# A change to a kernel

A Trainium2 kernel in Tile. Each change is traced through the code before it is run; then its result is given, and at the end why.

## The inputs

The reference program's inputs, by name, type and shape:

~~~text
x: float32 [32, 128, 512]
cond_1024: float32 [32, 512]
L0_cond_ln_g: float32 [512]
L0_cond_ln_b: float32 [512]
L0_cond_Wg: float32 [512, 512]
L0_cond_bg: float32 [512]
L0_cond_Wb: float32 [512, 512]
L0_cond_bb: float32 [512]
L0_cond_Wqkv: float32 [1536, 512]
L0_cond_bqkv: float32 [1536]
L0_cond_Wp: float32 [512, 512]
L0_cond_bp: float32 [512]
L0_cond_W1: float32 [2048, 512]
L0_cond_b1: float32 [2048]
L0_cond_W2: float32 [512, 2048]
L0_cond_b2: float32 [512]
L1_cond_norm1_w: float32 [512]
L1_cond_film1_w: float32 [512, 1024]
L1_cond_film1_b: float32 [1024]
L1_cond_q_w: float32 [512, 512]
L1_cond_q_b: float32 [512]
L1_cond_k_w: float32 [512, 512]
L1_cond_k_b: float32 [512]
L1_cond_v_w: float32 [512, 512]
L1_cond_v_b: float32 [512]
L1_cond_proj_w: float32 [512, 512]
L1_cond_proj_b: float32 [512]
L1_cond_norm2_w: float32 [512]
L1_cond_film2_w: float32 [512, 1024]
L1_cond_film2_b: float32 [1024]
L1_cond_mlp_w1: float32 [512, 2048]
L1_cond_mlp_b1: float32 [2048]
L1_cond_mlp_w2: float32 [2048, 512]
L1_cond_mlp_b2: float32 [512]
~~~

## The kernel

This version passes the check below.

~~~python
from contextlib import ExitStack
import concourse.bass as bass
import concourse.tile as tile
from concourse import mybir
from concourse.bass import ts
from concourse.masks import make_identity
from concourse._compat import with_exitstack
FP = mybir.dt.float32
FR = mybir.dt.float32r
HP = mybir.dt.float16
BF = mybir.dt.bfloat16
AF = mybir.ActivationFunctionType
ALU = mybir.AluOpType
AX = mybir.AxisListType
B, N, D = 32, 128, 512
P = 128
KC = D // P
HEADS, HD = 16, 32
F = 4 * D
FC = F // P
G = 4
NG = B // G
EPS_LN = 1e-5
EPS_RMS = 1e-6
ISD = float(D) ** -0.5
C_BQ0, C_BK0, C_BV0, C_BQ1, C_BK1, C_BV1, C_B1 = range(0, 28, 4)
NCOLS = C_B1 + FC
(R_BG, R_LNG, R_LNB, R_BB, R_SC1, R_SH1, R_N1, R_SC2, R_SH2, R_N2,
 R_BP0, R_BP1, R_B2) = range(13)
PARTS = ((0, 0), (0, 1), (1, 0))
@with_exitstack
def cond_seq_kernel(ctx: ExitStack, tc, x, condT, wcond, w0, w1, wm1, wm2, cols, rows, out):
    nc = tc.nc
    ctx.enter_context(nc.allow_non_contiguous_dma(reason="broadcast rows"))
    const = ctx.enter_context(tc.tile_pool(name="const", bufs=1))
    big = ctx.enter_context(tc.tile_pool(name="big", bufs=18))
    vp = ctx.enter_context(tc.tile_pool(name="vp", bufs=5))
    dp = ctx.enter_context(tc.tile_pool(name="dp", bufs=5))
    pp = ctx.enter_context(tc.tile_pool(name="pp", bufs=8))
    lp = ctx.enter_context(tc.tile_pool(name="lp", bufs=7))
    sm = ctx.enter_context(tc.tile_pool(name="sm", bufs=4))
    dram = ctx.enter_context(tc.tile_pool(name="dram", bufs=1, space=bass.MemoryType.DRAM))
    ps_mm = ctx.enter_context(tc.tile_pool(name="ps_mm", bufs=2, space=bass.MemoryType.PSUM))
    ps_s = ctx.enter_context(tc.tile_pool(name="ps_s", bufs=2, space=bass.MemoryType.PSUM))
    ps_e = ctx.enter_context(tc.tile_pool(name="ps_e", bufs=4, space=bass.MemoryType.PSUM))
    def mm_tile(name):
        return ps_mm.tile([P, D], FP, tag="mm", name=name)
    def s_tile(name):
        return ps_s.tile([P, D], FP, tag="s", name=name)
    def e_bank(name):
        return ps_e.tile([P, D], FP, tag="e", name=name)
    def w_tile(name, dt=FR, shape=(P, KC, D)):
        return big.tile(list(shape), dt, tag="w", name=name)
    def d_tile(name, dt=FR, shape=(P, 2, D)):
        return dp.tile(list(shape), dt, tag="d", name=name)
    def p_tile(name, dt=FP, shape=(P, D)):
        return pp.tile(list(shape), dt, tag="p", name=name)
    def l_tile(name):
        return lp.tile([P, D], FP, tag="l", name=name)
    def r_tile(name):
        return const.tile([P, D], FP, tag="row", bufs=3, name=name)
    def chunks(t, n=KC):
        return t.rearrange("p (c f) -> p c f", c=n)
    def load(t, src):
        nc.sync.dma_start(out=t, in_=src)
        return t
    def row_of(r, n=P, make=p_tile):
        t = make(f"row{r}")
        load(t[:n], rows[r].partition_broadcast(n))
        return t
    ident = const.tile([P, P], FP, name="ident")
    make_identity(nc, ident)
    neghalf = const.tile([P, 1], FP, name="neghalf")
    nc.gpsimd.memset(neghalf, -0.5)
    col = load(const.tile([P, NCOLS], FP, name="col"), cols)
    cT = load(const.tile([P, KC, B], FP, name="cT"), condT)
    def colb(name, o):
        t = p_tile(name, shape=(P, KC, P))
        nc.vector.tensor_copy(t, col[:, o : o + KC, None].to_broadcast([P, KC, P]))
        return t
    def split_sb(pair, sl, src):
        hi, lo = (t[sl] for t in pair)
        nc.vector.tensor_copy(hi, src)
        nc.gpsimd.tensor_tensor(lo, src, hi.bitcast(FP), ALU.subtract)
    def split_ps(pair, sl, ps):
        hi, lo = (t[sl] for t in pair)
        nc.scalar.copy(hi, ps)
        nc.vector.tensor_tensor(lo, ps, hi.bitcast(FP), ALU.subtract)
    def w_pair(name):
        return w_tile(f"{name}h"), w_tile(f"{name}l")
    def d_pair(name):
        t = d_tile(name)
        return t[:, 0], t[:, 1]
    def load_split(name, src):
        pair = w_pair(name)
        for k in range(KC):
            st = load(p_tile(f"{name}s{k}"), src[:, k])
            split_sb(pair, (slice(None), k), st)
        return pair
    def sub(pair, *sl):
        return tuple(t[(slice(None), *sl)] for t in pair)
    def mm3(make, terms, done=None):
        calls = [(a[pa], b[pb]) for a, b in terms for pa, pb in PARTS]
        n = len(calls)
        st = {}
        def call(j):
            if j == 0:
                st["ps"] = make()
            nc.tensor.matmul(st["ps"], *calls[j], start=(j == 0), stop=(j == n - 1))
            if j == n - 1 and done:
                done(st["ps"])
        return [lambda j=j: call(j) for j in range(n)]
    def run(*streams):
        order = sorted(
            ((j + 0.5) / len(s), i, j) for i, s in enumerate(streams) for j in range(len(s))
        )
        for _, i, j in order:
            streams[i][j]()
    mod = [dram.tile([B, D], FP, name=f"mod{j}") for j in range(6)]
    def cond_product(j):
        wc = load(w_tile(f"wc{j}", FP), wcond[:, j])
        ps = mm_tile(f"psc{j}")
        for k in range(KC):
            nc.tensor.matmul(ps[:B], cT[:, k, :], wc[:, k, :], start=(k == 0), stop=(k == KC - 1))
        return ps[:B]
    def cond_l0():
        g = p_tile("cg")[:B]
        a = p_tile("ca")[:B]
        b = p_tile("cb")[:B]
        ps = cond_product(0)
        nc.vector.tensor_tensor(g, ps, row_of(R_BG, B)[:B], ALU.add)
        nc.vector.tensor_tensor(a, g, row_of(R_LNG, B)[:B], ALU.mult)
        nc.sync.dma_start(out=mod[0], in_=a)
        nc.vector.tensor_tensor(g, g, row_of(R_LNB, B)[:B], ALU.mult)
        nc.vector.tensor_tensor(g, g, row_of(R_BB, B)[:B], ALU.add)
        ps = cond_product(1)
        nc.vector.tensor_tensor(b, ps, g, ALU.add)
        nc.sync.dma_start(out=mod[1], in_=b)
    def cond_scale(i, r_sc, r_n):
        a = p_tile(f"ca{i}")[:B]
        ps = cond_product(2 + 2 * i)
        nc.vector.scalar_tensor_tensor(a, ps, 1.0, row_of(r_sc, B)[:B], ALU.add, ALU.add)
        nc.vector.tensor_tensor(a, a, row_of(r_n, B)[:B], ALU.mult)
        nc.sync.dma_start(out=mod[2 + 2 * i], in_=a)
    def cond_shift(i, r_sh):
        b = p_tile(f"cb{i}")[:B]
        ps = cond_product(3 + 2 * i)
        nc.vector.tensor_tensor(b, ps, row_of(r_sh, B)[:B], ALU.add)
        nc.sync.dma_start(out=mod[3 + 2 * i], in_=b)
    def mod_tile(j, b):
        return load(l_tile(f"mod{j}_{b}"), mod[j][b].partition_broadcast(P))
    xs = [[x[ts(b, P), :] for b in range(B)]]
    for n in range(2):
        xs.append([dram.tile([P, D], FP, name=f"xs{n}_{b}") for b in range(B)])
    def load_x(layer, b, tag="x"):
        return load(l_tile(f"{tag}{layer}_{b}"), xs[layer][b])
    def stats_of(name, t, kind):
        st = sm.tile([P, 6], FP, tag="st", name=f"st{name}")
        nc.vector.bn_stats(st, t)
        mv = sm.tile([P, 2], FP, tag="mv", name=f"mv{name}")
        nc.vector.bn_aggr(mv, st)
        v = sm.tile([P, 1], FP, tag="v", name=f"v{name}")
        if kind == "ln":
            nc.vector.tensor_scalar(v, mv[:, 1:2], EPS_LN, None, ALU.add)
        else:
            nc.vector.scalar_tensor_tensor(
                v, mv[:, 0:1], mv[:, 0:1], mv[:, 1:2], ALU.mult, ALU.add
            )
            nc.vector.tensor_scalar(v, v, EPS_RMS, None, ALU.add)
        r = sm.tile([P, 1], FP, tag="r", name=f"r{name}")
        nc.gpsimd.tensor_tensor(r, v, neghalf, ALU.pow)
        return mv[:, 0:1], r
    hs = {}
    def prep(layer, b):
        g, i = divmod(b, G)
        name = f"n{layer}_{b}"
        if i == 0:
            hs[layer, g] = (
                w_pair(name),
                w_tile(f"{name}f", FP) if layer == 1 else None,
                sm.tile([P, G], FP, tag="us", name=f"us{name}") if layer == 1 else None,
            )
        pair, full, us = hs[layer, g]
        X = load_x(layer, b)
        m, r = stats_of(name, X, "rms" if layer else "ln")
        sc, sh = mod_tile(2 * layer, b), mod_tile(2 * layer + 1, b)
        h = p_tile(f"h{name}")
        if layer == 0:
            nc.vector.scalar_tensor_tensor(h, X, m, sc, ALU.subtract, ALU.mult)
            nc.vector.scalar_tensor_tensor(h, h, r, sh, ALU.mult, ALU.add)
        else:
            nc.vector.scalar_tensor_tensor(h, X, r, sc, ALU.mult, ALU.mult)
            nc.vector.tensor_tensor(h, h, sh, ALU.add)
        if layer == 1:
            nc.vector.scalar_tensor_tensor(
                X, h, 1.0, wu, ALU.mult, ALU.mult, accum_out=us[:, i : i + 1]
            )
        def rest():
            ps = s_tile(f"pst{name}")
            for c in range(KC):
                nc.tensor.transpose(ps[:, ts(c, P)], h[:, ts(c, P)], ident)
            split_ps(pair, (slice(None), slice(None), ts(i, P)), chunks(ps))
            if layer == 1:
                nc.scalar.copy(full[:, :, ts(i, P)], chunks(ps))
        return rest
    row0 = r_tile("row0")
    wu = r_tile("wu")
    W0 = {}
    qk, vs, es, os_ = {}, {}, {}, {}
    def l0_row():
        bvb = colb("bvb0", C_BV0)
        pair = d_pair("bvb0s")
        split_sb(pair, (slice(None),), bvb.rearrange("p c f -> p (c f)"))
        bp = row_of(R_BP0)
        def done(ps):
            nc.vector.scalar_tensor_tensor(row0, ps, ISD, bp, ALU.mult, ALU.add)
        run(mm3(
            lambda: mm_tile("psrow0"),
            [(sub(pair, ts(k, P)), sub(W0["p"], k)) for k in range(KC)],
            done,
        ))
    def values0(b):
        g, i = divmod(b, G)
        hT = hs[0, g][0]
        def done(ps):
            v = vp.tile([P, HEADS, 3, HD], BF, tag="v", name=f"v{b}")
            psv = ps.rearrange("p (h d) -> p h d", h=HEADS)
            nc.scalar.copy(v[:, :, 0], psv)
            r = p_tile(f"vr{b}")
            rv = r.rearrange("p (h d) -> p h d", h=HEADS)
            nc.vector.tensor_tensor(rv, psv, v[:, :, 0], ALU.subtract)
            nc.scalar.copy(v[:, :, 1], rv)
            nc.gpsimd.tensor_tensor(v[:, :, 2], rv, v[:, :, 1], ALU.subtract)
            vs[b] = v
        return mm3(
            lambda: mm_tile(f"psv{b}"),
            [(sub(hT, k, ts(i, P)), sub(W0["v"], k)) for k in range(KC)],
            done,
        )
    def qk0(s):
        g, c = divmod(s, KC)
        hT = hs[0, g][0]
        qk[s] = d_tile(f"qk{s}", FP)
        calls = []
        for a, (nm, bias) in enumerate((("q", C_BQ0), ("k", C_BK0))):
            def done(ps, a=a, bias=bias):
                nc.scalar.activation(
                    qk[s][:, a], ps, AF.Identity, bias=col[:, bias + c : bias + c + 1], scale=1.0
                )
            calls += mm3(
                lambda nm=nm: mm_tile(f"ps{nm}{s}"),
                [(sub(W0[nm], k, ts(c, P)), sub(hT, k)) for k in range(KC)],
                done,
            )
        return calls
    def energies(s):
        banks = [e_bank(f"pse{s}_{r}") for r in range(4)]
        es[s] = banks
        q, k = qk[s][:, 0], qk[s][:, 1]
        def call(i, r):
            nc.tensor.matmul(
                banks[r][:, ts(i, P)],
                q[32 * r : 32 * r + 32, ts(i, P)],
                k[32 * r : 32 * r + 32, ts(i, P)],
                start=True, stop=True,
            )
        return [lambda i=i, r=r: call(i, r) for i in range(G) for r in range(4)]
    def softmax0(s):
        banks = es[s]
        total = sm.tile([P, 4, G], FP, tag="total", name=f"total{s}")
        eT = w_tile(f"eT{s}", HP, (P, 4, 2 * G, P))
        for r in range(4):
            nm = sm.tile([P, G], FP, tag="nm", name=f"nm{s}_{r}", bufs=8)
            nc.vector.tensor_reduce(nm, chunks(banks[r]), AX.X, ALU.max, negate=True)
            e = p_tile(f"e{s}_{r}")
            for i in range(G):
                nc.scalar.activation(
                    e[:, ts(i, P)], banks[r][:, ts(i, P)], AF.Exp,
                    bias=nm[:, i : i + 1], scale=1.0, accum_out=total[:, r, i : i + 1],
                )
            e2 = p_tile(f"e2{s}_{r}", HP, (P, 2, D))
            nc.vector.tensor_copy(e2[:, 0], e)
            nc.gpsimd.tensor_tensor(e2[:, 1], e, e2[:, 0], ALU.subtract)
            nc.sync.dma_start_transpose(out=eT[:, r], in_=e2.rearrange("p a f -> p (a f)"))
        inv = sm.tile([P, 4, G], FP, tag="inv", name=f"inv{s}")
        nc.vector.reciprocal(inv, total)
        nc.vector.tensor_scalar(inv, inv, ISD, None, ALU.mult)
        es[s] = eT, inv
    def heads_out(s):
        g, c = divmod(s, KC)
        eT, inv = es.pop(s)
        if c == 0:
            os_[g] = w_tile(f"o{g}", FP)
        o = os_[g]
        for i in range(G):
            name = f"{s}_{i}"
            ps = s_tile(f"pso{name}")
            for r in range(4):
                v = vs[g * G + i][:, 4 * c + r].rearrange("p a d -> p (a d)")
                for a in range(2):
                    nc.tensor.matmul(
                        ps[:, ts(r, 3 * HD)], eT[:, r, a * G + i], v,
                        start=(a == 0), stop=(a == 1),
                    )
            t = sm.tile([P, 4, HD], FP, tag="ot", name=f"ot{name}", bufs=2)
            nc.vector.tensor_reduce(
                t, ps[:, : 4 * 3 * HD].rearrange("p (r a d) -> p r d a", r=4, a=3), AX.X, ALU.add
            )
            nc.gpsimd.tensor_tensor(
                o[:, i, ts(c, P)].rearrange("p (r d) -> p r d", r=4), t,
                inv[:, :, i : i + 1].to_broadcast([P, 4, HD]), ALU.mult,
            )
    def l0_turn(b):
        g, i = divmod(b, G)
        o = os_[g]
        ps = s_tile(f"psot{b}")
        for c in range(KC):
            nc.tensor.transpose(ps[:, ts(c, P)], o[:, i, ts(c, P)], ident)
        oT = d_pair(f"oT{b}")
        split_ps(oT, (slice(None),), ps)
        return oT
    def l0_end(b, oT):
        X = load_x(0, b, "xe")
        sc, sh = mod_tile(0, b), mod_tile(1, b)
        nc.gpsimd.tensor_tensor(X, X, row0, ALU.add)
        def done(ps):
            nc.vector.tensor_tensor(X, ps, X, ALU.add)
            m, r = stats_of(f"e{b}", X, "ln")
            t = p_tile(f"te{b}")
            nc.vector.scalar_tensor_tensor(t, X, m, sc, ALU.subtract, ALU.mult)
            nc.gpsimd.tensor_tensor(X, X, sh, ALU.add)
            nc.vector.scalar_tensor_tensor(X, t, r, X, ALU.mult, ALU.add)
            nc.sync.dma_start(out=xs[1][b], in_=X)
        return mm3(
            lambda: mm_tile(f"psp{b}"),
            [(sub(oT, ts(k, P)), sub(W0["p"], k)) for k in range(KC)],
            done,
        )
    cq = const.tile([P, KC], FP, name="cq")
    W1 = {}
    def l1_wu():
        wqT = load(w_tile("wu_w", FP), w1[:, 0])
        bb = colb("bwu", C_BK1)
        ps = mm_tile("pswu")
        for k in range(KC):
            nc.tensor.matmul(ps, bb[:, k], wqT[:, k], start=(k == 0), stop=(k == KC - 1))
        nc.vector.tensor_copy(wu, ps)
    def l1_product(nm, ja, jb, extra):
        a = load(w_tile(f"w1r{ja}", FP), w1[:, ja])
        bb = load(w_tile(f"w1r{jb}", FP), w1[:, jb])
        pair = w_pair(f"w1{nm}")
        for c in range(KC):
            ps = mm_tile(f"ps{nm}{c}")
            for k in range(KC):
                nc.tensor.matmul(
                    ps, a[:, k, ts(c, P)], bb[:, k], start=(k == 0), stop=(k == KC - 1)
                )
            split_ps(pair, (slice(None), c), ps)
        W1[nm] = pair
        extra(bb)
    def l1_cq(wkT):
        ps = mm_tile("pscq")
        for c in range(KC):
            for k in range(KC):
                nc.tensor.matmul(
                    ps[:, c : c + 1], wkT[:, k, ts(c, P)], col[:, C_BQ1 + k : C_BQ1 + k + 1],
                    start=(k == 0), stop=(k == KC - 1),
                )
        nc.vector.tensor_copy(cq, ps[:, :KC])
    def l1_row(wp):
        bb = colb("brow1", C_BV1)
        ps = mm_tile("psrow1")
        for k in range(KC):
            nc.tensor.matmul(ps, bb[:, k], wp[:, k], start=(k == 0), stop=(k == KC - 1))
        W1["row"] = r_tile("row1")
        nc.vector.tensor_tensor(W1["row"], ps, row_of(R_BP1), ALU.add)
    Ts, V1, S1 = {}, {}, {}
    def keys1(g):
        hT = hs[1, g][0]
        Ts[g] = w_tile(f"T{g}", FP)
        calls = []
        for c in range(KC):
            def done(ps, c=c):
                nc.scalar.activation(
                    Ts[g][:, c], ps, AF.Identity, bias=cq[:, c : c + 1], scale=1.0
                )
            calls += mm3(
                lambda c=c: mm_tile(f"psT{g}_{c}"),
                [(sub(W1["m"], k, ts(c, P)), sub(hT, k)) for k in range(KC)],
                done,
            )
        return calls
    def values1(g):
        hT = hs[1, g][0]
        V1[g] = w_pair(f"V{g}")
        calls = []
        for i in range(G):
            calls += mm3(
                lambda i=i: mm_tile(f"psV{g}_{i}"),
                [(sub(hT, k, ts(i, P)), sub(W1["vp"], k)) for k in range(KC)],
                lambda ps, i=i: split_ps(V1[g], (slice(None), i), ps),
            )
        return calls
    def scores1(g):
        full = hs[1, g][1]
        ps = e_bank(f"pss{g}")
        S1[g] = ps
        def call(i, c):
            nc.tensor.matmul(
                ps[:, ts(i, P)], Ts[g][:, c, ts(i, P)], full[:, c, ts(i, P)],
                start=(c == 0), stop=(c == KC - 1),
            )
        return [lambda i=i, c=c: call(i, c) for i in range(G) for c in range(KC)]
    def softmax1(g):
        ps, us = S1[g], hs[1, g][2]
        nm = sm.tile([P, G], FP, tag="nm", name=f"nm1_{g}", bufs=8)
        nc.vector.tensor_reduce(nm, chunks(ps), AX.X, ALU.max)
        nc.vector.tensor_tensor(nm, nm, us, ALU.add)
        nc.vector.tensor_tensor(nm, us, nm, ALU.subtract)
        nc.vector.tensor_scalar(nm, nm, ISD, None, ALU.mult)
        total = sm.tile([P, G], FP, tag="total", name=f"total1_{g}")
        e = p_tile(f"e1_{g}")
        for i in range(G):
            nc.scalar.activation(
                e[:, ts(i, P)], ps[:, ts(i, P)], AF.Exp,
                bias=nm[:, i : i + 1], scale=ISD, accum_out=total[:, i : i + 1],
            )
        inv = sm.tile([P, G], FP, tag="inv", name=f"inv1_{g}")
        nc.vector.reciprocal(inv, total)
        nc.vector.tensor_tensor(
            chunks(e), chunks(e), inv[:, :, None].to_broadcast([P, G, P]), ALU.mult
        )
        S1[g] = e
    def turn1(g):
        e = S1[g]
        pst = s_tile(f"psaT{g}")
        for i in range(G):
            nc.tensor.transpose(pst[:, ts(i, P)], e[:, ts(i, P)], ident)
        aT = d_pair(f"aT{g}")
        split_ps(aT, (slice(None),), pst)
        S1[g] = aT
    def out1(g, i):
        b = g * G + i
        X = load_x(1, b, "xe")
        nc.gpsimd.tensor_tensor(X, X, W1["row"], ALU.add)
        def done(ps):
            nc.vector.tensor_tensor(X, ps, X, ALU.add)
            nc.sync.dma_start(out=xs[2][b], in_=X)
        run(mm3(
            lambda: e_bank(f"pso1_{b}"),
            [(sub(S1[g], ts(i, P)), sub(V1[g], i))],
            done,
        ))
    def layer2(g, wa, wb, row2, between):
        hT = hs[2, g][0]
        def hidden(f):
            ps = mm_tile(f"psh{g}_{f}")
            run(mm3(
                lambda: ps,
                [(sub(wa[f // 4], k, ts(f % 4, P)), sub(hT, k)) for k in range(KC)],
            ))
            u = p_tile(f"u{g}_{f}")
            nc.scalar.activation(u, ps, AF.Gelu, bias=col[:, C_B1 + f : C_B1 + f + 1], scale=1.0)
            pair = d_pair(f"u{g}_{f}s")
            split_sb(pair, (slice(None),), u)
            return pair
        us = [hidden(0), hidden(1)]
        accs = [e_bank(f"acc{g}_{i}") for i in range(G)]
        for f in range(FC):
            if f + 2 < FC:
                us.append(hidden(f + 2))
            elif f + 2 == FC:
                between()
            for i in range(G):
                for j, (pa, pb) in enumerate(PARTS):
                    nc.tensor.matmul(
                        accs[i], us[f][pa][:, ts(i, P)], wb[f // 4][pb][:, f % 4, :],
                        start=(f == 0 and j == 0), stop=(f == FC - 1 and j == len(PARTS) - 1),
                    )
        for i in range(G):
            b = g * G + i
            X = load_x(2, b, "xe")
            nc.gpsimd.tensor_tensor(X, X, row2, ALU.add)
            nc.vector.tensor_tensor(X, accs[i], X, ALU.add)
            nc.sync.dma_start(out=out[ts(b, P), :], in_=X)
    STEPS = KC * NG
    cond_l0()
    rests = [prep(0, i) for i in range(2)]
    W0["q"] = load_split("w0q", w0[:, 0])
    for i in range(2, G):
        rests.append(prep(0, i))
    W0["k"] = load_split("w0k", w0[:, 1])
    for rest in rests:
        rest()
    W0["v"] = load_split("w0v", w0[:, 2])
    run(qk0(0))
    prep(0, G)()
    W0["p"] = load_split("w0p", w0[:, 3])
    extras = {
        1: l0_row,
        4: l1_wu,
        5: lambda: cond_scale(0, R_SC1, R_N1),
        6: lambda: cond_shift(0, R_SH1),
        7: lambda: cond_scale(1, R_SC2, R_N2),
        8: lambda: cond_shift(1, R_SH2),
    }
    for s in range(STEPS):
        g, c = divmod(s, KC)
        b = s + G + 1
        rest = prep(0, b) if b < B else prep(1, b - B)
        if s + 1 < STEPS:
            run(energies(s), qk0(s + 1))
        else:
            run(energies(s))
        softmax0(s)
        rest()
        if c == 0:
            if g:
                heads_out(s - 1)
            run(values0(g * G))
            run(values0(g * G + 1))
        elif c == 1:
            run(values0(g * G + 2))
            run(values0(g * G + 3))
            heads_out(s - 1)
        else:
            if g:
                for j in range(2):
                    bb = (g - 1) * G + 2 * (c - 2) + j
                    run(l0_end(bb, l0_turn(bb)))
            heads_out(s - 1)
        if s in extras:
            extras[s]()
    l1_product("m", 0, 1, l1_cq)
    heads_out(STEPS - 1)
    l1_product("vp", 2, 3, l1_row)
    for i in range(G):
        bb = (NG - 1) * G + i
        run(l0_end(bb, l0_turn(bb)))
    wa = []
    for g in range(NG):
        if g == 0:
            run(keys1(0))
            run(values1(0))
        run(scores1(g))
        softmax1(g)
        if g + 1 < NG:
            for i in range(G):
                b = (g + 1) * G + i + 1
                if b < B:
                    prep(1, b)()
            run(keys1(g + 1))
        turn1(g)
        if g + 1 < NG:
            run(values1(g + 1))
        for i in range(G):
            out1(g, i)
    for i in range(G):
        prep(2, i)()
    wa = [load_split(f"w2a{q}", wm1[:, q]) for q in range(4)]
    row2 = load(r_tile("row2"), rows[R_B2].partition_broadcast(P))
    wb = [load_split(f"w2b{q}", wm2[:, q]) for q in range(4)]
    for g in range(NG):
        def between(g=g):
            if g + 1 < NG:
                for i in range(G):
                    prep(2, (g + 1) * G + i)()
        layer2(g, wa, wb, row2, between)
def kernel(**inputs):
    import numpy as np
    import concourse.bacc as bacc
    from concourse.bass_utils import run_bass_kernel_spmd
    a = {k: np.asarray(v) for k, v in inputs.items()}
    def by_parts(*ws):
        w = np.concatenate(ws, axis=1)
        k, m = w.shape
        return w.reshape(k // P, P, m // D, D).transpose(1, 2, 0, 3)
    def chunked(v):
        return v.reshape(-1, P).T
    wqkv = a["L0_cond_Wqkv"].reshape(D, 3, D)
    bqkv = a["L0_cond_bqkv"].reshape(D, 3)
    f1b, f2b = a["L1_cond_film1_b"], a["L1_cond_film2_b"]
    cols = np.concatenate(
        [
            chunked(v)
            for v in (
                bqkv[:, 0], bqkv[:, 1], bqkv[:, 2],
                a["L1_cond_q_b"], a["L1_cond_k_b"], a["L1_cond_v_b"], a["L1_cond_mlp_b1"],
            )
        ],
        axis=1,
    )
    rows = np.stack(
        [
            a["L0_cond_bg"], a["L0_cond_ln_g"], a["L0_cond_ln_b"], a["L0_cond_bb"],
            f1b[:D], f1b[D:], a["L1_cond_norm1_w"], f2b[:D], f2b[D:], a["L1_cond_norm2_w"],
            a["L0_cond_bp"], a["L1_cond_proj_b"], a["L1_cond_mlp_b2"],
        ]
    )
    feeds = {
        "x": a["x"].reshape(B * N, D),
        "condT": a["cond_1024"].reshape(B, KC, P).transpose(2, 1, 0),
        "wcond": by_parts(
            a["L0_cond_Wg"].T, a["L0_cond_Wb"].T, a["L1_cond_film1_w"], a["L1_cond_film2_w"]
        ),
        "w0": by_parts(wqkv[:, 0].T, wqkv[:, 1].T, wqkv[:, 2].T, a["L0_cond_Wp"].T),
        "w1": by_parts(
            a["L1_cond_q_w"].T, a["L1_cond_k_w"].T, a["L1_cond_v_w"].T, a["L1_cond_proj_w"]
        ),
        "wm1": by_parts(a["L1_cond_mlp_w1"]),
        "wm2": a["L1_cond_mlp_w2"].reshape(4, KC, P, D).transpose(2, 0, 1, 3),
        "cols": cols,
        "rows": rows,
    }
    nc = bacc.Bacc("TRN2", target_bir_lowering=False, num_devices=1, dynamic_dma_scratch_size=4096)
    arrays, args = {}, []
    for name, v in feeds.items():
        v = np.ascontiguousarray(v)
        arrays[f"in_{name}"] = v
        args.append(
            nc.dram_tensor(
                f"in_{name}", v.shape, mybir.dt.from_np(v.dtype), kind="ExternalInput"
            ).ap()
        )
    args.append(nc.dram_tensor("out_dram", (B * N, D), FP, kind="ExternalOutput").ap())
    with tile.TileContext(nc) as tc:
        cond_seq_kernel(tc, *args)
    r = run_bass_kernel_spmd(nc, [arrays], core_ids=[0])
    return r.results[0]["out_dram"].reshape(B, N, D)
~~~

## The check

Each version is built for the chip and then run in the instruction-level simulator with its race detector on. The run must end, and the outputs must be finite and agree with the reference within bounds. A version can fail by a data race, a semaphore race, a deadlock, NaN or inf, wrong values, a read of memory that it has not written, or a refusal by the build. The simulator fills memory that was never written with NaN and refuses most reads of bytes that still belong to an earlier tile. Tile gives a tile its slot at its first write; tiles of one tag take their slots in the order in which the code first writes them, while other ready work may be reordered; a deadlock over slots is found when the kernel is built.

## Change 1, to the kernel above

~~~diff
--- before.py
+++ after.py
@@ -33,8 +33,7 @@
     nc = tc.nc
     ctx.enter_context(nc.allow_non_contiguous_dma(reason="broadcast rows"))
     const = ctx.enter_context(tc.tile_pool(name="const", bufs=1))
-    big = ctx.enter_context(tc.tile_pool(name="big", bufs=18))
-    vp = ctx.enter_context(tc.tile_pool(name="vp", bufs=5))
+    big = ctx.enter_context(tc.tile_pool(name="big", bufs=20))
     dp = ctx.enter_context(tc.tile_pool(name="dp", bufs=5))
     pp = ctx.enter_context(tc.tile_pool(name="pp", bufs=8))
     lp = ctx.enter_context(tc.tile_pool(name="lp", bufs=7))
@@ -118,10 +117,10 @@
             streams[i][j]()
     mod = [dram.tile([B, D], FP, name=f"mod{j}") for j in range(6)]
     def cond_product(j):
-        wc = load(w_tile(f"wc{j}", FP), wcond[:, j])
         ps = mm_tile(f"psc{j}")
         for k in range(KC):
-            nc.tensor.matmul(ps[:B], cT[:, k, :], wc[:, k, :], start=(k == 0), stop=(k == KC - 1))
+            wc = load(p_tile(f"wc{j}_{k}"), wcond[:, j, k])
+            nc.tensor.matmul(ps[:B], cT[:, k, :], wc, start=(k == 0), stop=(k == KC - 1))
         return ps[:B]
     def cond_l0():
         g = p_tile("cg")[:B]
@@ -223,7 +222,9 @@
         g, i = divmod(b, G)
         hT = hs[0, g][0]
         def done(ps):
-            v = vp.tile([P, HEADS, 3, HD], BF, tag="v", name=f"v{b}")
+            if b % 2 == 0:
+                vs[b] = w_tile(f"v{b}", BF, (P, 2, HEADS, 3, HD))
+            v = vs[b // 2 * 2][:, b % 2]
             psv = ps.rearrange("p (h d) -> p h d", h=HEADS)
             nc.scalar.copy(v[:, :, 0], psv)
             r = p_tile(f"vr{b}")
@@ -231,7 +232,6 @@
             nc.vector.tensor_tensor(rv, psv, v[:, :, 0], ALU.subtract)
             nc.scalar.copy(v[:, :, 1], rv)
             nc.gpsimd.tensor_tensor(v[:, :, 2], rv, v[:, :, 1], ALU.subtract)
-            vs[b] = v
         return mm3(
             lambda: mm_tile(f"psv{b}"),
             [(sub(hT, k, ts(i, P)), sub(W0["v"], k)) for k in range(KC)],
@@ -292,17 +292,19 @@
         if c == 0:
             os_[g] = w_tile(f"o{g}", FP)
         o = os_[g]
-        for i in range(G):
-            name = f"{s}_{i}"
-            ps = s_tile(f"pso{name}")
-            for r in range(4):
-                v = vs[g * G + i][:, 4 * c + r].rearrange("p a d -> p (a d)")
-                for a in range(2):
-                    nc.tensor.matmul(
-                        ps[:, ts(r, 3 * HD)], eT[:, r, a * G + i], v,
-                        start=(a == 0), stop=(a == 1),
-                    )
-            t = sm.tile([P, 4, HD], FP, tag="ot", name=f"ot{name}", bufs=2)
+        st = {}
+        def call(i, r, j):
+            if r == 0 and j == 0:
+                st[i] = s_tile(f"pso{s}_{i}")
+            ps = st[i]
+            b = g * G + i
+            v = vs[b // 2 * 2][:, b % 2, 4 * c + r].rearrange("p a d -> p (a d)")
+            nc.tensor.matmul(
+                ps[:, ts(r, 3 * HD)], eT[:, r, j * G + i], v, start=(j == 0), stop=(j == 1)
+            )
+            if r < 3 or j == 0:
+                return
+            t = sm.tile([P, 4, HD], FP, tag="ot", name=f"ot{s}_{i}", bufs=2)
             nc.vector.tensor_reduce(
                 t, ps[:, : 4 * 3 * HD].rearrange("p (r a d) -> p r d a", r=4, a=3), AX.X, ALU.add
             )
@@ -310,6 +312,10 @@
                 o[:, i, ts(c, P)].rearrange("p (r d) -> p r d", r=4), t,
                 inv[:, :, i : i + 1].to_broadcast([P, 4, HD]), ALU.mult,
             )
+        return [
+            lambda i=i, r=r, j=j: call(i, r, j)
+            for i in range(G) for r in range(4) for j in range(2)
+        ]
     def l0_turn(b):
         g, i = divmod(b, G)
         o = os_[g]
@@ -339,11 +345,11 @@
     cq = const.tile([P, KC], FP, name="cq")
     W1 = {}
     def l1_wu():
-        wqT = load(w_tile("wu_w", FP), w1[:, 0])
         bb = colb("bwu", C_BK1)
         ps = mm_tile("pswu")
         for k in range(KC):
-            nc.tensor.matmul(ps, bb[:, k], wqT[:, k], start=(k == 0), stop=(k == KC - 1))
+            wq = load(p_tile(f"wu_w{k}"), w1[:, 0, k])
+            nc.tensor.matmul(ps, bb[:, k], wq, start=(k == 0), stop=(k == KC - 1))
         nc.vector.tensor_copy(wu, ps)
     def l1_product(nm, ja, jb, extra):
         a = load(w_tile(f"w1r{ja}", FP), w1[:, ja])
@@ -384,22 +390,27 @@
                 nc.scalar.activation(
                     Ts[g][:, c], ps, AF.Identity, bias=cq[:, c : c + 1], scale=1.0
                 )
-            calls += mm3(
+            calls.append(mm3(
                 lambda c=c: mm_tile(f"psT{g}_{c}"),
                 [(sub(W1["m"], k, ts(c, P)), sub(hT, k)) for k in range(KC)],
                 done,
-            )
+            ))
         return calls
     def values1(g):
         hT = hs[1, g][0]
-        V1[g] = w_pair(f"V{g}")
         calls = []
         for i in range(G):
-            calls += mm3(
+            def done(ps, i=i):
+                if i % 2 == 0:
+                    V1[g, "t"] = w_tile(f"V{g}_{i}", FR, (P, 2, 2, D))
+                t = V1[g, "t"]
+                V1[g, i] = t[:, i % 2, 0], t[:, i % 2, 1]
+                split_ps(V1[g, i], (slice(None),), ps)
+            calls.append(mm3(
                 lambda i=i: mm_tile(f"psV{g}_{i}"),
                 [(sub(hT, k, ts(i, P)), sub(W1["vp"], k)) for k in range(KC)],
-                lambda ps, i=i: split_ps(V1[g], (slice(None), i), ps),
-            )
+                done,
+            ))
         return calls
     def scores1(g):
         full = hs[1, g][1]
@@ -446,11 +457,9 @@
         def done(ps):
             nc.vector.tensor_tensor(X, ps, X, ALU.add)
             nc.sync.dma_start(out=xs[2][b], in_=X)
-        run(mm3(
-            lambda: e_bank(f"pso1_{b}"),
-            [(sub(S1[g], ts(i, P)), sub(V1[g], i))],
-            done,
-        ))
+        return mm3(
+            lambda: e_bank(f"pso1_{b}"), [(sub(S1[g], ts(i, P)), V1[g, i])], done
+        )
     def layer2(g, wa, wb, row2, between):
         hT = hs[2, g][0]
         def hidden(f):
@@ -469,8 +478,7 @@
         for f in range(FC):
             if f + 2 < FC:
                 us.append(hidden(f + 2))
-            elif f + 2 == FC:
-                between()
+            between(f)
             for i in range(G):
                 for j, (pa, pb) in enumerate(PARTS):
                     nc.tensor.matmul(
@@ -493,8 +501,9 @@
     for rest in rests:
         rest()
     W0["v"] = load_split("w0v", w0[:, 2])
+    rest = prep(0, G)
     run(qk0(0))
-    prep(0, G)()
+    rest()
     W0["p"] = load_split("w0p", w0[:, 3])
     extras = {
         1: l0_row,
@@ -504,67 +513,83 @@
         7: lambda: cond_scale(1, R_SC2, R_N2),
         8: lambda: cond_shift(1, R_SH2),
     }
+    rest = prep(0, G + 1)
     for s in range(STEPS):
         g, c = divmod(s, KC)
-        b = s + G + 1
-        rest = prep(0, b) if b < B else prep(1, b - B)
-        if s + 1 < STEPS:
-            run(energies(s), qk0(s + 1))
-        else:
-            run(energies(s))
+        b = s + G + 2
+        nrest = prep(0, b) if b < B else prep(1, b - B)
+        run(
+            energies(s),
+            qk0(s + 1) if s + 1 < STEPS else [],
+            heads_out(s - 2) if s > 1 else [],
+        )
         softmax0(s)
         rest()
-        if c == 0:
-            if g:
-                heads_out(s - 1)
-            run(values0(g * G))
-            run(values0(g * G + 1))
-        elif c == 1:
-            run(values0(g * G + 2))
-            run(values0(g * G + 3))
-            heads_out(s - 1)
-        else:
-            if g:
-                for j in range(2):
-                    bb = (g - 1) * G + 2 * (c - 2) + j
-                    run(l0_end(bb, l0_turn(bb)))
-            heads_out(s - 1)
+        rest = nrest
+        for j in range(2):
+            if c < 2:
+                run(values0(g * G + 2 * c + j))
+            elif g:
+                bb = (g - 1) * G + 2 * (c - 2) + j
+                run(l0_end(bb, l0_turn(bb)))
         if s in extras:
             extras[s]()
+    run(heads_out(STEPS - 2))
     l1_product("m", 0, 1, l1_cq)
-    heads_out(STEPS - 1)
+    rest()
+    run(heads_out(STEPS - 1))
     l1_product("vp", 2, 3, l1_row)
+    rest = prep(1, 2)
     for i in range(G):
         bb = (NG - 1) * G + i
         run(l0_end(bb, l0_turn(bb)))
+    rest()
+    prep(1, 3)()
+    rest = prep(1, 4)
     wa = []
-    for g in range(NG):
-        if g == 0:
-            run(keys1(0))
-            run(values1(0))
-        run(scores1(g))
-        softmax1(g)
-        if g + 1 < NG:
-            for i in range(G):
-                b = (g + 1) * G + i + 1
-                if b < B:
-                    prep(1, b)()
-            run(keys1(g + 1))
-        turn1(g)
-        if g + 1 < NG:
-            run(values1(g + 1))
+    def prep_next(b):
+        nonlocal rest
+        rest()
+        rest = prep(1, b) if b < B else prep(2, b - B) if b < B + G else (lambda: None)
+    for g in range(-1, NG):
+        n = g + 1
+        K = keys1(n) if n < NG else [[]] * 4
+        V = values1(n) if n < NG else [[]] * 4
+        if g >= 0:
+            run(scores1(g), K[0])
+            softmax1(g)
+        else:
+            run(K[0])
+        b = (g + 2) * G
+        run(K[1])
+        prep_next(b + 1)
+        run(K[2])
+        prep_next(b + 2)
+        run(K[3])
+        if g >= 0:
+            turn1(g)
         for i in range(G):
-            out1(g, i)
-    for i in range(G):
-        prep(2, i)()
-    wa = [load_split(f"w2a{q}", wm1[:, q]) for q in range(4)]
+            run(V[i])
+            if i in (0, 2):
+                prep_next(b + 3 + i // 2)
+            if g >= 0:
+                run(out1(g, i))
+        if 2 <= g < 5:
+            wa.append(load_split(f"w2a{g-2}", wm1[:, g - 2]))
+    wa.append(load_split("w2a3", wm1[:, 3]))
     row2 = load(r_tile("row2"), rows[R_B2].partition_broadcast(P))
     wb = [load_split(f"w2b{q}", wm2[:, q]) for q in range(4)]
+    rest2 = {}
     for g in range(NG):
-        def between(g=g):
-            if g + 1 < NG:
-                for i in range(G):
-                    prep(2, (g + 1) * G + i)()
+        def between(f, g=g):
+            if g + 1 == NG:
+                return
+            b = (g + 1) * G
+            i, q = divmod(f, 3)
+            if i < G and q == 0:
+                rest2[i] = prep(2, b + i)
+            if i < G and q == 2:
+                rest2[i]()
         layer2(g, wa, wb, row2, between)
 def kernel(**inputs):
     import numpy as np
~~~

### Trace

**Step 1. Hunks.**
- Pools: `big` 18→20 slots, `vp` removed.
- `cond_product`, `l1_wu`: weights arrive by chunk in tag "p".
- `values0`: two batches share one "w" tile, `vs` keyed by the even b.
- `heads_out`: returns 32 closures with psum tag "s".
- `keys1`, `values1`: lists of streams; V tiles hold two batches each.
- `out1`: returns a stream.
- `layer2`: `between(f)` at each f.
- Driver: prep split into start and `rest`, heads two steps late, layer 1 loop from g=-1, `wa` loaded inside it.

**Step 2. Space.** The pools nearly fill SBUF, so the sum is in bytes per partition.
- Large pools: big 20·8192=163840; dp 5·4096=20480; pp 8·2048=16384; lp 7·2048=14336. Sum 215040.
- const: ident 512, neghalf 32, col 40·4=160, cT 512, rows 6144, cq 32: 7392.
- sm: st, mv, v, r, us 5·128=640; total, nm, inv 768; ot 1024: 2432.
- Total 224864. The active size is 229376; with `dynamic_dma_scratch_size=4096` that leaves about 225,100. It fits by about 250 bytes. The old total was 223840.

The Trainium skill (SBUF page) gives 224 KiB active per partition and takes the DMA scratch out of it.

**Step 3. New shapes.** The v tile is 2·16·3·32·2=6144 bytes and the V tile 2·2·512·4=8192, both at most 8192. `wcond[:, j, k]` is [128,512], matching a "p" tile. `vs[...][:, b % 2, 4*c+r]` is [128,3,32], contiguous, 96 columns as before. `V1[g, i]` is a two-element tuple, which `b[pb]` indexes. No operand changes engine or memory kind.

**Step 4. Heads two steps late.** Are v, eT and inv present? At s=2, `heads_out(0)` needs v for batches 0..3, written at s=0 and s=1. At s=5, `heads_out(3)` runs in the `run` before `values0(6)`. `es.pop(s-2)` finds `(eT, inv)` set by `softmax0(s-2)`. Three inv tiles at most fit four slots. After the loop, 30 and 31 run. `l0_turn` for group g starts at s=4g+6, after `heads_out(4g+3)` at s=4g+5. Group 7 turns follow `run(heads_out(STEPS - 1))`.

**Step 5. PSUM interleaving.** `run(energies, qk0, heads_out)` mixes tags e (4), mm (2) and s (2), eight banks in all. Could one group's start destroy another's partial sum? A `first_mm` clears bits over its own bank × quadrants only (PSUM page). In a heads bank the order is r outer, j inner, so each r closes before the next start. The streams never share a bank. `scores1` with `K[0]` is the same case, c innermost.

**Step 6. Slots of tag "w", layer 0.** W0 holds 8.
- c=0: two hT pairs 4, eT 2, old v 2 plus new 1, o 1: 18.
- c=2: W0 8, hT at most 4, eT 2, v 2, o 2: 18.
- s=27: `rest()` of prep(1,0) writes pair and full (3); group 7's pair adds 2; eT 2, v 2, o 2, W0 8: 19.
- s=28: 8+5+2+3+1=19. s=30: 8+5+2+2+2=19.

At most 19 of 20, each release depending on earlier-written code.

**Step 7. The prep sequence.** Does the tail follow on from the loop? b=s+6, so s=26..31 start prep(1,0)..prep(1,5). Yet the tail starts prep(1,2), prep(1,3), prep(1,4) again, and g=-1 starts prep(1,5) again. Are these repeats harmful? Inputs `xs[1][2..5]` were stored at s=7..10 by `l0_end`, and `wu` and mod 2, 3 are unchanged, so identical values are rewritten. `prep(1,4)` has i=0 and replaces `hs[1,1]` with fresh tiles; the old ones have no readers. prep(1,4..7) all write the new tiles before keys1(1), with the rest of 7 run by `prep_next(8)`. Repeated names already occur, since `mod0_b` is made in both `prep` and `l0_end`. us tiles: old and new us1, us0 and us2 fit four slots. The repeat is waste, not error.

At s=31 "w" holds W0p 2, hs 6, eT 2, v 2, o 2: 14. `l1_product("m")` adds 4 with one eT gone: 17.

**Step 8. Layer 1 handoff.** Each g calls `prep_next` with b+1..b+4, b=4(g+2). At g=-1: 5,6,7,8; the last finishes 7 and starts 8. At g=0, `keys1(1)` reads complete tiles. At g=5 b=28 ends with prep(2,0), reading `xs[2][0]`, stored by out1 at g=0. At g=6 prep(2,1..3) run and the 36 call finishes batch 3. At g=7 `K` and `V` are empty and `rest` is the no-op. `nonlocal rest` binds the outer name.

**Step 9. Slots, g=5, the tightest.** `wa` holds 6 (loaded at the ends of g=2,3,4), W1 holds 4.
- K[0]: V5 2, full5 1, Ts5 1, hs6 3, Ts6 1: 18.
- After `scores1(5)`, Ts5 and full5 go; hs7 comes with `prep_next(29)`: 6+4+2+3+1+3=19.
- V[0] opens V6 tile 0: 20.
- V[2] opens V6 tile 1. Is V5 tile 0 free? `out1(5,0)` and `out1(5,1)` precede `run(V[2])`, so it returns: still 20.

g=6: 6+4+3+Ts7 1+hs7 3+hs[2,0] 2=19. The count reaches the limit and no further.

**Step 10. Layer 2.** wa 8, wb 8, hs[2,g] 2, hs[2,g+1] 2: 20. hs[2,g+1] is first written at f=2, after the previous group's pair was last read by hidden(15). `divmod(f,3)` starts batch i at f=3i and finishes at 3i+2; all four end by f=11. `row2` takes a slot of "row" freed by row0.

**Step 11. Small pools.** "p": two waiting h tiles leave six for e, e2, vr, te and chunks; each wc chunk frees after its matmul. In layer 1, e lives from `softmax1` to `turn1` beside one or two h tiles. "l": X, sc, sh close within each helper. "d": at most three or four of five.

**Step 12. Weighing.** No fault followed through to failure. The riskiest new access is V6 tile 1 at g=5, closed by `run(out1(g, i))` for i=1 ahead of `run(V[2])`. Next are the roughly 250 spare bytes, then the repeated preps, which rewrite equal values. The forecast is a pass, with slots or space as the residual doubt.

Verdict before the run: it passes the check (chance of passing: 83 in 100).

### Result

The version passed the check.

## Why change 1 passed

A near version read memory that it had not written, or went out of bounds:

~~~text
RuntimeError: Attempt to read data for sbuf tensor v2_737 (id: 151) accessed memory that's uninitialized
~~~

From that version to this one:

~~~diff
--- before.py
+++ after.py
@@ -118,8 +118,8 @@
     mod = [dram.tile([B, D], FP, name=f"mod{j}") for j in range(6)]
     def cond_product(j):
-        wc = load(w_tile(f"wc{j}", FP), wcond[:, j])
         ps = mm_tile(f"psc{j}")
         for k in range(KC):
-            nc.tensor.matmul(ps[:B], cT[:, k, :], wc[:, k, :], start=(k == 0), stop=(k == KC - 1))
+            wc = load(p_tile(f"wc{j}_{k}"), wcond[:, j, k])
+            nc.tensor.matmul(ps[:B], cT[:, k, :], wc, start=(k == 0), stop=(k == KC - 1))
         return ps[:B]
     def cond_l0():
@@ -346,9 +346,9 @@
     W1 = {}
     def l1_wu():
-        wqT = load(w_tile("wu_w", FP), w1[:, 0])
         bb = colb("bwu", C_BK1)
         ps = mm_tile("pswu")
         for k in range(KC):
-            nc.tensor.matmul(ps, bb[:, k], wqT[:, k], start=(k == 0), stop=(k == KC - 1))
+            wq = load(p_tile(f"wu_w{k}"), w1[:, 0, k])
+            nc.tensor.matmul(ps, bb[:, k], wq, start=(k == 0), stop=(k == KC - 1))
         nc.vector.tensor_copy(wu, ps)
     def l1_product(nm, ja, jb, extra):
@@ -519,24 +519,21 @@
         b = s + G + 2
         nrest = prep(0, b) if b < B else prep(1, b - B)
-        if s + 1 < STEPS:
-            run(energies(s), qk0(s + 1))
-        else:
-            run(energies(s))
+        run(
+            energies(s),
+            qk0(s + 1) if s + 1 < STEPS else [],
+            heads_out(s - 2) if s > 1 else [],
+        )
         softmax0(s)
         rest()
         rest = nrest
-        pv = heads_out(s - 1) if s else []
         for j in range(2):
-            half = pv[:16] if j == 0 else pv[16:]
-            half = [] if j == 0 else pv
             if c < 2:
-                run(values0(g * G + 2 * c + j), half)
+                run(values0(g * G + 2 * c + j))
             elif g:
                 bb = (g - 1) * G + 2 * (c - 2) + j
-                run(l0_end(bb, l0_turn(bb)), half)
-            else:
-                run(half)
+                run(l0_end(bb, l0_turn(bb)))
         if s in extras:
             extras[s]()
+    run(heads_out(STEPS - 2))
     l1_product("m", 0, 1, l1_cq)
     rest()
@@ -554,5 +551,5 @@
         nonlocal rest
         rest()
-        rest = prep(1, b) if b < B else prep(2, b - B)
+        rest = prep(1, b) if b < B else prep(2, b - B) if b < B + G else (lambda: None)
     for g in range(-1, NG):
         n = g + 1
~~~

The change's weakest place is the order between `values0` and `heads_out`. `heads_out(0)` reads v of batches 0 to 3, and batch 3's half of tile `v2` is written only by `done`, at the twelfth and last call of `values0(3)`, in step s=1.

The near version ran `run(values0(g * G + 2 * c + j), half)` with `half` set to `heads_out(s - 1)` at j=1. `run` sorts by (j+0.5)/len. The last values call sits at 11.5/12=0.958, but heads call 24, the first for i=3, sits at 24.5/32=0.766. Calls 24 to 30 therefore came before the write in the code. The tile already existed, made by batch 2, so Python raised nothing. Tile orders accesses as the code writes them, so a read written first waits for no later write. The message names `v2_737`, the very tile; the exact instruction is likely, as the message does not print it.

This version passes `heads_out(s - 2) if s > 1 else []` into the run with energies and qk0, so `heads_out(0)` comes at s=2, after `run(values0(g * G + 2 * c + j))` finished batches 2 and 3 at s=1. In the kernel before the change, `run(values0(g * G + 3))` finished before `heads_out(s - 1)` was called. The rule comes from the code and the message.

On a chip. No chip run of this version is shown, and a pass in the simulator leaves that open.

The trace in hindsight. Step 4 decided it: "written at s=0 and s=1" is the ordering the near version lacked. It did not test an interleaving of `values0` with `heads_out`, and step 12 ranked another access as riskiest.

Step 7 is false at "adds 4 with one eT gone: 17". The o tile of group 6 is also finished, last read by `l0_turn(27)` at s=31. That leaves W0p 2, hs 6, eT 1, v 2, o 1, which is 12, and 16 with the four new ones. Step 6 is false at "s=30: 8+5+2+2+2=19": W0v was last read by `values0(31)` at s=29, so W0 holds 6 and the sum is 17. Step 9 is false at "g=6: 6+4+3+Ts7 1+hs7 3+hs[2,0] 2=19": the third V tile comes with `run(V[i])`, after `run(K[3])` has read `W1["m"]` for the last time, so W1 holds 2 and the sum is 17. All three counts are too high, so the peaks of 19 and 20 stand.

The space total of 224864, the 20-slot peak at g=5 and the interleaving at 0.766 recount as stated or derived. The pass settles the doubts over space, slots and the repeated preps for the build and the simulator only.

To carry over. When straight-line code becomes streams merged by fractional position, compare the position of the producer's last call with that of the consumer's first read of each part of a shared tile, since half a tile may exist while the other half is unwritten.
